# A change to a kernel

A Trainium2 kernel in raw Bass. Each change is traced through the code before it is run; then its result is given, and at the end why.

## The inputs

The reference program's inputs, by name, type and shape:

~~~text
x: float32 [4, 256, 128]
ctx_768: float32 [4, 512, 96]
g_xattn: float32 [2]
g_ffn: float32 [2]
L0_xattn_Wq: float32 [128, 128]
L0_xattn_bq: float32 [128]
L0_xattn_Wk: float32 [96, 128]
L0_xattn_bk: float32 [128]
L0_xattn_Wv: float32 [96, 128]
L0_xattn_bv: float32 [128]
L0_ffn_w_gate: float32 [352, 128]
L0_ffn_w_up: float32 [352, 128]
L0_ffn_w_down: float32 [128, 352]
L1_xattn_Wq: float32 [128, 128]
L1_xattn_bq: float32 [128]
L1_xattn_Wk: float32 [96, 128]
L1_xattn_bk: float32 [128]
L1_xattn_Wv: float32 [96, 128]
L1_xattn_bv: float32 [128]
L1_xattn_W1: float32 [128, 256]
L1_xattn_b1: float32 [256]
L1_xattn_W2: float32 [256, 128]
L1_xattn_b2: float32 [128]
L1_ffn_Wr: float32 [128, 8]
L1_ffn_W1: float32 [8, 128, 512]
L1_ffn_b1: float32 [8, 512]
L1_ffn_W2: float32 [8, 512, 128]
L1_ffn_b2: float32 [8, 128]
~~~

## The kernel

This version passes the check below. Parts that the changes do not touch are left out, as marked.

~~~python
from contextlib import ExitStack
import concourse.bass as bass
from concourse import mybir
ALU = mybir.AluOpType
ACT = mybir.ActivationFunctionType
AX_X = mybir.AxisListType.X
F32 = mybir.dt.float32
BF16 = mybir.dt.bfloat16
I32 = mybir.dt.int32
U32 = mybir.dt.uint32
P = 128
B, LQ, D = 4, 256, 128
LK, DT = 512, 96
NT = LQ // P
NC = LK // P
H, DH = 16, 8
HG, NG = 4, 4
FI = 352
QB = 16
E, F = 8, 512
T = B * LQ
TILES = T // P + E - 1
RING = 5
FC = F // P
REGION = T
EPS = 1e-5
Q_PARTS = [2, 1, 0, 1, 0, 0]
K_PARTS = [0, 1, 2, 0, 1, 0]
STACK = len(Q_PARTS) * DH
FILL = 112
# ... lines 31 to 38 stand in the diff
        (1.5, "w_norm"), (5.5, "s0"), (10.5, "w_magic"), (7.5, "v0"), (7.5, "pT0"), (11, "w_add"), (11, "pv0"),
        (14, "w_sub"), (13.5, "k1"), (13, "s1"), (14.5, "w_out"), (18, "k1_rest"), (17.5, "v1"), (15.5, "pT1"),
        (17.5, "k1_mid"), (17.5, "pv1"), (18, "w_turn"), (21.5, "k1_last"), (29.5, "k1_store")],
    "B": [
        (19.5, "b_stat"), (22, "b_ln"), (23, "xq_amax"), (23, "xq_inv"), (25, "xq_exp"), (25, "xq_magic"),
        (25, "xq_add"), (25, "xq_sub"), (28, "xqT"), (27.5, "b12"), (30, "gate0"), (32, "up0"), (35, "gate1"),
        (32.5, "hq_amax0"), (32.5, "hq_inv0"), (36, "up1"), (35.5, "hq_exp0"), (35.5, "hq_magic0"),
        (35.5, "hq_add0"), (35.5, "hq_sub0"), (38, "hq_amax1"), (38, "hq_inv1"), (41, "hq_exp1"), (41, "hq_magic1"),
        (41, "hq_add1"), (41.9, "hq_sub1"), (45, "hqT0"), (47, "down0"), (49, "hqT1"), (51, "down1"),
        (52.5, "c_stat"), (54, "c_ln"), (56, "cT"), (57, "q1"), (57, "q1_rest"), (59, "q1_mid"), (61, "q1_last"),
        (62.5, "q1_store")],
    "C": [
# ... lines 51 to 64 left out
        (132.5, "d_ln"), (135.5, "dT"), (137.5, "logit"), (137.5, "equal"), (137.5, "prefer"), (137.5, "first"),
        (137.5, "choose"), (138.5, "route"), (138.5, "gate"), (141, "rank"), (139.5, "dest")],
}
START = {"A": [0, 26, 58, 90], "B": [0, 32, 64, 96], "C": [0, 32, 64, 96]}
def in_order():
    steps = [(START[c][b] + s, i, b, n) for c in CHAINS for i, (s, n) in enumerate(CHAINS[c]) for b in range(B)]
    return [(b, n) for _, _, b, n in sorted(steps)]
ORDER = in_order()
def walk(shares):
    for b, name in ORDER:
        if name in shares:
            shares[name](b)
class Steps:
    def __init__(self, sem, names):
        self.sem, self.names, self.made = sem, names, 0
        self.at = {n: i + 1 for i, n in enumerate(names)}
        assert len(self.at) == len(names)
    def step(self, b, name):
        self.made += 1
        assert self.made == b * len(self.names) + self.at[name], (b, name, self.made)
        return self.sem, 1
    def after(self, b, name):
        return self.sem, b * len(self.names) + self.at[name]
# ... lines 88 to 93 left out
A_PE = ["ctxT", "k0", "aT", "q0"] + [f"{n}{t}" for t in range(NT) for n in ("s", "pT", "pv")]
A_ACT = ["ctxT", "k0", "a_ln0", "a_ln1", "aT", "q0"] + [f"{n}{t}" for t in range(NT) for n in ("p", "pT")]
# ... lines 96 to 101 left out
B_PE = ["xqT", "gate0", "up0", "gate1", "up1", "hqT0", "down0", "hqT1", "down1", "cT", "q1"]
B_ACT = ["xqT", "th0", "th1", "hqT0", "hqT1", "c_ln0", "c_ln1", "cT", "q1", "q1a"]
# ... lines 104 to 107 left out
SCORES = [f"s{g}_{i}" for g in range(NG) for i in range(8)]
GROUPS = [f"g{g}" for g in range(NG)]
SPLITS = [f"n{g}_{x}" for g in range(NG) for x in "arbc"]
UNITS = [f"e{g}_{i}" for g in range(NG) for i in range(8)]
T_PE = ["oT0", "oT1", "outT", "w1", "w2", "dT", "logit", "rank"]
T_DVE = (["orc0", "o0", "orc1", "o1", "x3"] + ln_names("d")
         + ["lmx", "leq", "lrank", "lfirst", "onehot", "lsub", "lsum", "pmax", "gate", "pos", "pick", "dest", "desti",
            "count"])
T_ACT = ["outT", "h0", "h1", "d_ln0", "d_ln1", "dT", "lexp"]
T_POOL = root_names("d") + ["tokens"]
def flamingo_kernel(nc, a):
    out = a["out"]
    with ExitStack() as ctx:
        def sb(name, shape, dt=F32):
            return ctx.enter_context(nc.sbuf_tensor(name, shape, dt))
        def pb(name, shape, dt=F32):
            return ctx.enter_context(nc.psum_tensor(name, shape, dt))
        def sem(name):
# ... lines 126 to 133 stand in the diff
        onesb = sb("onesb", [P, P], BF16)
        below = sb("below", [P, P], BF16)
        ones_rows = sb("ones_rows", [3, LK], BF16)
# ... lines 137 to 143 stand in the diff
        gains = sb("gains", [P, 4])
        wq0 = sb("wq0", [P, P])
        wk0 = sb("wk0", [DT + 1, P])
        wv0 = sb("wv0", [DT + 1, P])
# ... lines 148 to 161 left out
        w1s = sb("w1s", [P, RING * F])
# ... lines 163 to 168 left out
        x_in = sb("x_in", [P, B * LQ])
        ctxT = sb("ctxT", [DT + 1, LK])
# ... lines 171 to 175 left out
        v_all = sb("v_all", [P, B * NC * D])
# ... lines 177 to 195 left out
        x1_all = sb("x1_all", [P, B * LQ])
# ... lines 197 to 205 left out
        xqT = sb("xqT", [P, LQ])
# ... lines 207 to 215 left out
        qs = sb("qs", [ROWS, NG * HG * LQ], BF16)
        ks = sb("ks", [ROWS, NG * HG * LK], BF16)
        b_rows = ks[0:3, 0:E * (F + D)]
        nmx = sb("nmx", [P, NG * NT * HG])
        nmr = sb("nmr", [P, 2 * NG * NT * HG])
        nmp = sb("nmp", [P, NG * NT * 3 * HG], BF16)
        nmT = sb("nmT", [3 * HG, NG * LQ], BF16)
# ... lines 223 to 236 left out
        ou = sb("ou", [P, NG * LQ])
# ... lines 238 to 242 left out
        pay = sb("pay", [P, NT * PAY])
# ... lines 244 to 255 left out
        dest = sb("dest", [P, NT])
        desti = sb("desti", [P, NT], I32)
# ... lines 258 to 264 left out
        t_exp = sb("t_exp", [P, TILES])
        t_off = sb("t_off", [P, TILES])
        t_used = sb("t_used", [P, TILES])
        t_row = sb("t_row", [P, TILES])
# ... lines 269 to 275 stand in the diff
        ehT = pT[:, o + RING * P:o + RING * (P + F)]
# ... lines 277 to 287 stand in the diff
        psD = pb("psD", [P, 512])
        psG = pb("psG", [P, 512])
        psX = pb("psX", [P, 512])
        ape, aact = Steps(sem("a_pe"), A_PE), Steps(sem("a_act"), A_ACT)
# ... lines 292 to 306 left out
        tdve, tpool = Steps(sem("tail_dve"), T_DVE), Steps(sem("tail_pool"), T_POOL)
# ... lines 308 to 311 left out
        g_loaded, b_rows_loaded = sem("g_loaded"), sem("b_rows_loaded")
        ones_done, consts = sem("ones_done"), sem("consts")
        kp_stored, qp_stored = sem("kp_stored"), sem("qp_stored")
        qk_loaded = [sem(f"qk_loaded{g}") for g in range(NG)]
# ... lines 316 to 330 stand in the diff
        w1_slot_loaded = [sem(f"w1_slot_loaded{u}") for u in range(RING)]
        bias_dve2, b1_ready = sem("tile_bias_dve"), sem("tile_bias_ready")
        def r3(ap, n):
            return ap.rearrange("p (n i) -> p n i", n=n)
        def wide(ap, n):
            m = ap.shape[1]
            return ap.rearrange("p (m o) -> p m o", o=1).broadcast_to([ap.shape[0], m, n])
        def stacked(x, g, w, first=0, last=ROWS):
            return x[first:last, g * HG * w:(g + 1) * HG * w]
        block = ctx.enter_context(nc.Block())
        def load_ctx(sp, b):
            sp.dma_start(r3(ctx_in[:, :], NC), a["ctx_768"][b].rearrange("(c p) d -> p c d", p=P)
                         ).then_inc(ctx_loaded, 16)
        def store_parts(sp, b, dram, parts, w, stored):
            n, o = len(Q_PARTS), 0
            for k in range(3):
                sp.dma_start(dram[(b * n + o) * P:(b * n + o + 3 - k) * P, :].rearrange("(s p) m -> p s m", p=P),
                             parts[k]).then_inc(stored, 16)
                o += 3 - k
        def load_parts(sp, b, dst, dram, g, w):
# ... lines 351 to 371 stand in the diff
                if len(src.shape) == 1:
                    src = src.rearrange("(a d) -> a d", a=1) if dst.shape[0] == 1 else src.rearrange("(d a) -> d a", a=1)
                sp.dma_start(dst, src).then_inc(loaded, 16)
            load_ctx(sp, 0)
            load(wk0[0:DT, :], a["L0_xattn_Wk"], wk_loaded)
            load(wk0[DT:DT + 1, :], a["L0_xattn_bk"], wk_loaded)
            load(bq[:, 0:1], a["L0_xattn_bq"], wq_loaded)
            load(wv0[0:DT, :], a["L0_xattn_Wv"], wv_loaded)
            load(wv0[DT:DT + 1, :], a["L0_xattn_bv"], wv_loaded)
            sp.wait_ge(pad_ready, 1)
            for w, col in ((a["L0_ffn_w_gate"], 0), (a["L0_ffn_w_up"], FI)):
                r = 0
                while r < FI:
                    n = min(FI - r, P - (col + r) % P)
                    q, j = (col + r) % P, (col + r) // P
                    load(qw_in[q:q + n, j * D:(j + 1) * D], w[r:r + n, :], qw_loaded)
                    r += n
            load(qw_in[:, 6 * D:NQW], a["L0_ffn_w_down"], qw_loaded)
            load(gains[:, 0:2], a["g_xattn"].partition_broadcast(P), g_loaded)
            load(gains[:, 2:4], a["g_ffn"].partition_broadcast(P), g_loaded)
            load(wk1_in[0:DT, :], a["L1_xattn_Wk"], w1_loaded)
            load(wk1_in[DT:DT + 1, :], a["L1_xattn_bk"], w1_loaded)
            load(wq1_in, a["L1_xattn_Wq"], w1_loaded)
            load(bq1_in, a["L1_xattn_bq"], w1_loaded)
            load(wv1[0:DT, :], a["L1_xattn_Wv"], wv_loaded)
            load(wv1[DT:DT + 1, :], a["L1_xattn_bv"], wv_loaded)
            sp.wait_ge(*ape.after(0, "ctxT"))
            load_ctx(sp, 1)
            load(b12[:, 0:F], a["L1_ffn_b1"], b12_loaded)
            load(b12[:, F:F + D], a["L1_ffn_b2"], b12_loaded)
            load(r3(x_in[:, LQ:B * LQ], (B - 1) * NT), a["x"][1:B].rearrange("b (t p) d -> p (b t) d", p=P),
                 x_rest_loaded)
            load(ff_w1[:, :], a["L1_xattn_W1"], w_loaded)
            load(ff_b1[:, 0:1], a["L1_xattn_b1"][0:P], w_loaded)
            load(ff_b1[:, 1:2], a["L1_xattn_b1"][P:2 * P], w_loaded)
            load(ff_w2[:, :, :], a["L1_xattn_W2"].rearrange("(c p) d -> p c d", p=P), w_loaded)
            load(ff_b2[:, :], a["L1_xattn_b2"].partition_broadcast(P), w_loaded)
            load(wr[:, :], a["L1_ffn_Wr"], w_loaded)
            sp.wait_ge(ones_done, 1)
            sp.wait_ge(stacks_cleared, 2)
            sp.dma_start(r3(ks[FILL:ROWS, :], H),
                         ones_rows[:, :].rearrange("s (o m) -> s o m", o=1).broadcast_to([3, H, LK])
                         ).then_inc(ks_ones, 16)
            sp.dma_start(w2e[:, :].rearrange("p (e c d) -> p (e c) d", e=E, d=D),
                         a["L1_ffn_W2"].rearrange("e (c p) d -> p (e c) d", p=P)).then_inc(ew_loaded, 16)
            def ctxT(b):
                if 0 < b < B - 1:
                    sp.wait_ge(*ape.after(b, "ctxT"))
                    load_ctx(sp, b + 1)
            def k1_store(b):
                sp.wait_ge(*k1_parts.after(b, "k1c"))
                p = r3(k1p[:, :], 3)
                store_parts(sp, b, k_parts, (p, p[:, 0:2, :], p[:, 0:1, :]), LK, kp_stored)
            def q1_store(b):
                sp.wait_ge(*q1_parts.after(b, "q1c"))
                p = r3(q1p[:, :], 3)
                store_parts(sp, b, q_parts, (p, p[:, 1:3, :], p[:, 2:3, :]), LQ, qp_stored)
            def load_group(g):
                def f(b):
                    if g == 0:
                        sp.wait_ge(kp_stored, 48 * (b + 1))
                    if b:
                        sp.wait_ge(*scoresT.after(b - 1, f"e{g}_7"))
                    load_parts(sp, b, ks, k_parts, g, LK)
                    if g == 0:
                        sp.wait_ge(qp_stored, 48 * (b + 1))
                    load_parts(sp, b, qs, q_parts, g, LQ)
                return f
            def n_move(g):
                def f(b):
                    sp.wait_ge(*copied.after(b, f"g{g}"))
                    sp.dma_start(stacked(qs, g, LQ, FILL, ROWS),
                                 nmT[:, g * LQ:(g + 1) * LQ]).then_inc(nm_loaded[g], 16)
                return f
            def experts_in(b):
                if b == 0:
# ... lines 448 to 463 stand in the diff
            return nc.tensor.matmul(o, l, r, start=start, stop=stop, **k)
        def mm4(o, l, r, start=True, stop=True):
            for j in range(4):
                last = nc.tensor.matmul(o[32 * j:32 * j + 32, :], l[:, 32 * j:32 * j + 32], r, start=start, stop=stop,
# ... lines 468 to 473 left out
        def pe_steps(pe):
            s = {}
            def step(name):
                return lambda f: s.__setitem__(name, f)
            @step("ctxT")
            def _(b):
# ... lines 480 to 485 left out
                last.then_inc(*ape.step(b, "ctxT"))
            @step("k0")
            def _(b):
# ... lines 489 to 491 left out
                pe.wait_ge(*aact.after(b, "ctxT"))
                mm4(psD[:, :], wk0[:, :], ctxT[:, :]).then_inc(*ape.step(b, "k0"))
            @step("k1")
            def _(b):
# ... lines 496 to 498 left out
                mm4(psX[:, :], wk1[:, :], ctxT[:, :]).then_inc(*kv_pe.step(b, "k1"))
            for name, w in (("v0", wv0), ("v1", wv1)):
                @step(name)
                def _(b, name=name, w=w):
# ... lines 503 to 508 left out
                    for c in range(NC):
                        last = mm4(psX[:, c * D:(c + 1) * D], ctxT[:, c * P:(c + 1) * P], w[:, :])
                    last.then_inc(*kv_pe.step(b, name))
            @step("aT")
            def _(b):
                pe.wait_ge(*aact.after(b, "k0"))
                pe.wait_ge(*aact.after(b, "a_ln1"))
                transposes(psD, ln_a, NT).then_inc(*ape.step(b, "aT"))
            @step("q0")
            def _(b):
                if b == 0:
                    pe.wait_ge(wq_loaded, 32)
                pe.wait_ge(*aact.after(b, "aT"))
                mm4(psD[:, 0:LQ], wq0[:, :], lnT[:, :]).then_inc(*ape.step(b, "q0"))
            for t in range(NT):
                @step(f"s{t}")
                def _(b, t=t):
                    pe.wait_ge(*(aact.after(b, "q0") if t == 0 else adve.after(b, "x10")))
# ... lines 527 to 551 left out
            @step("xqT")
            def _(b):
# ... lines 554 to 556 left out
                transposes(psG, xq, NT).then_inc(*bpe.step(b, "xqT"))
            for t in range(NT):
                @step(f"gate{t}")
                def _(b, t=t):
                    if b == 0 and t == 0:
                        pe.wait_ge(set_act, 3)
                    pe.wait_ge(*(bact.after(b, "xqT") if t == 0 else bdve.after(b, "h0")))
                    mm4(psG[:, 0:FI], xqT[:, t * P:(t + 1) * P], guT[:, 0:FI]).then_inc(*bpe.step(b, f"gate{t}"))
                @step(f"up{t}")
                def _(b, t=t):
                    pe.wait_ge(*bdve.after(b, f"u{t}"))
                    mm4(psG[:, 0:FI], xqT[:, t * P:(t + 1) * P], guT[:, FI:2 * FI]).then_inc(*bpe.step(b, f"up{t}"))
# ... lines 569 to 584 left out
            @step("cT")
            def _(b):
                pe.wait_ge(*bact.after(b, "c_ln1"))
                transposes(psG, ln_c, NT).then_inc(*bpe.step(b, "cT"))
            @step("q1")
            def _(b):
                pe.wait_ge(*bact.after(b, "cT"))
                mm4(psG[:, 0:LQ], wq1[:, :], ln_cT[:, :]).then_inc(*bpe.step(b, "q1"))
            for g in range(NG):
# ... lines 594 to 643 left out
                def _(b, g=g):
# ... lines 645 to 647 left out
                    if g < NG - 1:
                        pe.wait_ge(*copied.after(b, f"g{g + 1}"))
                    elif b < B - 1:
# ... lines 651 to 660 left out
            for t in range(NT):
                @step(f"oT{t}")
                def _(b, t=t):
                    if t:
                        pe.wait_ge(*tdve.after(b, "o0"))
                    else:
                        pe.wait_ge(*ou_ready.after(b, "g3"))
                        if b:
                            pe.wait_ge(*tdve.after(b - 1, "count"))
                        else:
                            pe.wait_ge(*kv_act.after(B - 1, "v1"))
                    for g in range(NG):
                        last = nc.tensor.transpose(psX[:, g * P:(g + 1) * P],
                                                   ou[:, g * LQ + t * P:g * LQ + (t + 1) * P], ident[:, :])
                    last.then_inc(*tpe.step(b, f"oT{t}"))
            @step("outT")
            def _(b):
                pe.wait_ge(*tdve.after(b, "o1"))
# ... lines 679 to 696 left out
            def _(b):
                pe.wait_ge(*tact.after(b, "d_ln1"))
                for t in range(NT):
                    last = nc.tensor.transpose(psX[:, t * P:(t + 1) * P], pay[:, t * PAY:t * PAY + D], ident[:, :])
# ... lines 701 to 708 left out
            def _(b):
                pe.wait_ge(*tdve.after(b, "lsub"))
# ... lines 711 to 718 left out
        def slot(x, u, w):
            u = u % RING
# ... lines 721 to 725 left out
        def turn_bank(k):
            return (psD[:, 0:P], psX[:, 0:P])[k % 2]
        def down_bank(k):
            return (psC[:, 0:D], psG[:, 0:D])[k % 2]
# ... lines 730 to 736 stand in the diff
        def pe_up(pe, k):
            pe.wait_ge(e_xT, k + 1)
            pe.wait_ge(w1_slot_loaded[k % RING], 16 * (k // RING) + 16)
            if k >= 2:
# ... lines 741 to 745 left out
        def pe_down(pe, k, e):
            if k >= 2:
                pe.wait_ge(e_out, k - 1)
            mm(down_bank(k), onesb[0:3, :], b_rows[:, bass.ds(e * (F + D) + F, D)], True, False)
            for c in range(FC):
                pe.wait_ge(e_act, FC * k + c + 1)
                last = mm(down_bank(k), slot(ehT, k, F)[:, c * P:(c + 1) * P], w2e[:, bass.ds(e * F + c * D, D)], False,
# ... lines 753 to 755 left out
        def _(pe):
# ... lines 757 to 759 left out
            def v1(b):
                if b == 0:
                    pe.wait_ge(consts, CONSTS)
# ... lines 763 to 773 left out
            pe.wait_ge(plan_dve, PLAN)
# ... lines 775 to 792 left out
        def act_steps(act):
            s = {}
            def step(name):
                return lambda f: s.__setitem__(name, f)
# ... lines 797 to 810 left out
            def _(b):
                act_ln(act, b, "d", 3, lambda t: pay[:, t * PAY + D:t * PAY + 2 * D],
                       lambda t: pay[:, t * PAY:t * PAY + D], tact, tpool)
            for name, dst in (("ctxT", ctxT[0:DT, :]), ("k0", k0T[:, :])):
                @step(name)
                def _(b, name=name, dst=dst):
                    act.wait_ge(*ape.after(b, name))
                    if name == "ctxT" and b:
# ... lines 819 to 847 left out
            @step("aT")
            def _(b):
                act.wait_ge(*ape.after(b, "aT"))
                nc.scalar.copy(lnT[:, :], psD[:, 0:LQ]).then_inc(*aact.step(b, "aT"))
            @step("q0")
            def _(b):
                act.wait_ge(*ape.after(b, "q0"))
                if b == 0:
                    act.wait_ge(bqs_ready, 1)
                nc.scalar.activation(q0T[:, :], psD[:, 0:LQ], ACT.Identity, bias=bqs[:, 0:1],
                                     scale=float(D) ** -0.5).then_inc(*aact.step(b, "q0"))
            for t in range(NT):
# ... lines 860 to 869 left out
                @step(f"gate{t}")
                def _(b, t=t):
                    act.wait_ge(*bpe.after(b, f"gate{t}"))
# ... lines 873 to 890 left out
            @step("xqT")
            def _(b):
                act.wait_ge(*bpe.after(b, "xqT"))
                nc.scalar.copy(xqT[:, :], psG[:, 0:LQ]).then_inc(*bact.step(b, "xqT"))
            @step("cT")
            def _(b):
                act.wait_ge(*bpe.after(b, "cT"))
                nc.scalar.copy(ln_cT[:, :], psG[:, 0:LQ]).then_inc(*bact.step(b, "cT"))
# ... lines 899 to 909 left out
            for g in range(NG):
# ... lines 911 to 922 left out
                                             ACT.Exp).then_inc(*probs.step(b, f"e{g}_{i}"))
                @step(f"values{g}")
                def _(b, g=g):
                    act.wait_ge(*values.after(b, f"g{g}"))
# ... lines 927 to 933 stand in the diff
                act.wait_ge(*tpe.after(b, "outT"))
                nc.scalar.copy(oT[:, :], psX[:, 0:LQ]).then_inc(*tact.step(b, "outT"))
            @step("w1")
            def _(b):
# ... lines 938 to 946 left out
            def _(b):
                act.wait_ge(*tdve.after(b, "lsub"))
                nc.scalar.activation(lexp[:, :], lsub[:, :], ACT.Exp).then_inc(*tact.step(b, "lexp"))
            return s
        def w1_load(act, k):
            e = act.value_load(exp_i[0:1, bass.ds(k, 1)], min_val=0, max_val=E - 1)
            act.dma_start(slot(w1s, k, F), a["L1_ffn_W1"][bass.ds(e, 1)].rearrange("o d f -> (o d) f")
                          ).then_inc(w1_slot_loaded[k % RING], 16)
        def act_tile(act, k):
# ... lines 956 to 960 left out
            if k + RING < TILES:
                w1_load(act, k + RING)
        @block.scalar
        def _(act):
            def load(dst, src, loaded):
                act.dma_start(dst, src).then_inc(loaded, 16)
            load(r3(x_in[:, 0:LQ], NT), a["x"][0].rearrange("(t p) d -> p t d", p=P), x_loaded)
            load(wq0[:, :], a["L0_xattn_Wq"], wq_loaded)
            s = act_steps(act)
            v0_step = s["v0"]
            def v0_and_constants(b):
# ... lines 972 to 974 left out
                v0_step(b)
                if b == 0:
                    act.wait_ge(w1_loaded, 64)
                    for dst, src in ((wk1[:, :], wk1_in), (wq1[:, :], wq1_in), (bq1_row, bq1_in)):
# ... lines 979 to 984 stand in the diff
                w1_load(act, k)
            nc.scalar.activation(th[:, 0:1], gains[:, 0:1], ACT.Gelu)
            act.wait_ge(b1_ready, 1)
            for k in range(TILES):
# ... lines 989 to 997 left out
        def quant_shares(dve, s, names, steps, pool, p, src, n, o, before=None):
# ... lines 999 to 1014 left out
            def exponent(b):
                dve.wait_ge(*pool.after(b, f"{p}_norm"))
                nc.vector.tensor_scalar(exp.bitcast(I32), norm.bitcast(I32), 0x7F800000, None,
# ... lines 1018 to 1029 left out
        def dve_steps(dve):
            s = {}
            def step(name):
                return lambda f: s.__setitem__(name, f)
# ... lines 1034 to 1042 left out
            for t in range(NT):
# ... lines 1044 to 1061 left out
                @step(f"gate{t}")
# ... lines 1063 to 1078 left out
                def _(b, t=t):
                    dve.wait_ge(*tpe.after(b, f"oT{t}"))
                    o = psX[:, :].rearrange("p (h e) -> p h e", e=32)
                    nc.vector.reciprocal(orc[:, t * H:(t + 1) * H].rearrange("p (h o) -> p h o", o=1),
                                         o[:, :, DH:DH + 1]).then_inc(*tdve.step(b, f"orc{t}"))
                    dve.wait_ge(*tdve.after(b, f"orc{t}"))
                    nc.vector.tensor_tensor(r3(o1[:, t * D:(t + 1) * D], H), o[:, :, 0:DH],
                                            wide(orc[:, t * H:(t + 1) * H], DH), ALU.mult).then_inc(*tdve.step(b, f"o{t}"))
# ... lines 1087 to 1119 left out
            def _(b):
# ... lines 1121 to 1123 left out
                w_step(nc.vector.tensor_tensor(w_norm.rearrange("p (n i) -> p n i", i=QB), w3, wide(w_inv, QB), ALU.mult))
            @step("w_magic")
            def _(b):
                if b:
                    return
                w_step(nc.vector.tensor_scalar(w_exp.bitcast(I32), w_norm.bitcast(I32), 0x7F800000, None,
# ... lines 1130 to 1142 left out
            def _(b):
                if b:
                    return
                w_step(nc.vector.tensor_tensor(w_add.rearrange("p (n i) -> p n i", i=QB),
                                               w_add.rearrange("p (n i) -> p n i", i=QB), wide(w_scale, QB), ALU.mult))
# ... lines 1148 to 1161 left out
            for g in range(NG):
# ... lines 1163 to 1178 left out
            pv = r3(pay[:, :], NT)
            lg = r3(psX[:, 0:NT * E], NT)
            def done(i, b, x):
                i.then_inc(*tdve.step(b, x))
                dve.wait_ge(*tdve.after(b, x))
            @step("w2")
            def _(b):
# ... lines 1186 to 1192 stand in the diff
            def _(b):
                dve_stat(dve, b, tdve, "d", lambda t: pay[:, t * PAY + D:t * PAY + 2 * D], 3)
            @step("logit")
            def _(b):
                dve.wait_ge(*tpe.after(b, "logit"))
                nc.vector.tensor_reduce(lmx[:, :], lg, AX_X, ALU.max).then_inc(*tdve.step(b, "lmx"))
            @step("equal")
            def _(b):
                dve.wait_ge(*tdve.after(b, "lmx"))
                nc.vector.tensor_tensor(r3(leq[:, :], NT), lg, wide(lmx[:, :], E),
                                        ALU.is_ge).then_inc(*tdve.step(b, "leq"))
            @step("prefer")
            def _(b):
                if b == 0:
                    dve.wait_ge(consts, CONSTS)
                dve.wait_ge(*tdve.after(b, "leq"))
                nc.vector.tensor_tensor(lrank[:, :], leq[:, :], first_w[:, :],
                                        ALU.mult).then_inc(*tdve.step(b, "lrank"))
            @step("first")
            def _(b):
                dve.wait_ge(*tdve.after(b, "lrank"))
                nc.vector.tensor_reduce(lfirst[:, :], r3(lrank[:, :], NT), AX_X,
                                        ALU.max).then_inc(*tdve.step(b, "lfirst"))
            @step("choose")
            def _(b):
                dve.wait_ge(*tdve.after(b, "lfirst"))
                nc.vector.tensor_tensor(r3(onehot[:, :], NT), r3(lrank[:, :], NT), wide(lfirst[:, :], E),
                                        ALU.is_equal).then_inc(*tdve.step(b, "onehot"))
                nc.vector.tensor_tensor(r3(lsub[:, :], NT), lg, wide(lmx[:, :], E),
                                        ALU.subtract).then_inc(*tdve.step(b, "lsub"))
            @step("route")
            def _(b):
                dve.wait_ge(*tact.after(b, "lexp"))
                nc.vector.tensor_reduce(lsum[:, :], r3(lexp[:, :], NT), AX_X, ALU.add).then_inc(*tdve.step(b, "lsum"))
            @step("gate")
            def _(b):
                dve.wait_ge(*tdve.after(b, "lsum"))
                done(nc.vector.reciprocal(pmax[:, :], lsum[:, :]), b, "pmax")
                nc.vector.tensor_scalar(pv[:, :, 2 * D:2 * D + 1], pmax[:, :].rearrange("p (t o) -> p t o", o=1),
                                        tg[:, 3:4], None, ALU.mult).then_inc(*tdve.step(b, "gate"))
            @step("rank")
            def _(b):
                dve.wait_ge(*tpe.after(b, "rank"))
                done(nc.vector.tensor_tensor(pos[:, :], psX[:, 0:NT * E], count[:, :], ALU.add), b, "pos")
# ... lines 1237 to 1243 stand in the diff
            return s
        def dve_turned(dve, k):
            dve.wait_ge(e_turned, k + 1)
            nc.vector.tensor_copy(slot(xgT, k, P), turn_bank(k)).then_inc(e_xT, 1)
        def dve_tile(dve, k):
            u = k % RING
# ... lines 1250 to 1252 left out
            if k >= RING:
                dve.wait_ge(out_scattered[u], 16 * (k // RING))
            nc.vector.scalar_tensor_tensor(eo[:, u * D:(u + 1) * D], down_bank(k),
                                           xg[:, u * PAY + 2 * D:u * PAY + 2 * D + 1],
                                           xg[:, u * PAY + D:u * PAY + 2 * D], ALU.mult, ALU.add).then_inc(e_out, 1)
        @block.vector
        def _(dve):
            dve.memset(pay[:, :], 0.0)
            dve.memset(ones_rows[:, :], 1.0).then_inc(ones_done, 1)
            nc.vector.memset(ctxT[DT:DT + 1, :], 1.0).then_inc(v_pad, 1)
# ... lines 1263 to 1273 left out
            def b12(b):
                b12_step(b)
                if b == 0:
# ... lines 1277 to 1280 left out
                    dve.wait_ge(consts, CONSTS)
# ... lines 1282 to 1286 left out
            def plan(i, wait=True):
                pn[0] += 1
                i.then_inc(plan_dve, 1)
                if wait:
                    dve.wait_ge(plan_dve, pn[0])
            dve.wait_ge(*tdve.after(B - 1, "count"))
# ... lines 1293 to 1296 left out
            ends = tile_end[:, :].rearrange("p (o e) -> p o e", o=1).broadcast_to([P, TILES, E])
            sizes = n_tiles[:, :].rearrange("p (o e) -> p o e", o=1).broadcast_to([P, TILES, E])
            plan(nc.vector.tensor_tensor(r3(passed[:, :], TILES), ends, r3(tile_no[:, :], TILES), ALU.is_le))
            plan(nc.vector.tensor_tensor(r3(skipped[:, :], TILES), r3(passed[:, :], TILES), sizes, ALU.mult))
            plan(nc.vector.tensor_reduce(t_off[:, :], r3(skipped[:, :], TILES)[:, :, 0:E - 1], AX_X, ALU.add), False)
            plan(nc.vector.tensor_reduce(t_exp[:, :], r3(passed[:, :], TILES)[:, :, 0:E - 1], AX_X, ALU.add), False)
            plan(nc.vector.tensor_scalar(t_used[:, :].rearrange("p (k o) -> p k o", o=1),
                                         r3(passed[:, :], TILES)[:, :, E - 1:E], -1.0, 1.0, ALU.mult, ALU.add))
            plan(nc.vector.tensor_tensor(t_row[:, :], r3(tile_no[:, :], TILES)[:, :, 0:1].rearrange("p k o -> p (k o)"),
                                         t_off[:, :], ALU.subtract), False)
            plan(nc.vector.tensor_copy(exp_i[:, 0:TILES], t_exp[:, :]))
            plan(nc.vector.scalar_tensor_tensor(t_row2[:, :], t_exp[:, :], float(REGION // P), t_row[:, :], ALU.mult,
                                                ALU.add))
            plan(nc.vector.scalar_tensor_tensor(t_row3[:, :], t_row2[:, :], -float(E * REGION // P), t_used[:, :],
                                                ALU.add, ALU.mult))
            plan(nc.vector.tensor_scalar(exp_i[:, TILES:2 * TILES], t_row3[:, :], float(P), float(E * REGION), ALU.mult,
                                         ALU.add))
            tiles = t_exp[:, :].rearrange("p (k o) -> p k o", o=1).broadcast_to([P, TILES, E])
            nc.vector.tensor_tensor(r3(t_is[:, :], TILES), tiles, r3(exp_no[:, :], TILES), ALU.is_equal
                                    ).then_inc(bias_dve2, 1)
            dve.wait_ge(bias_dve2, 2)
            nc.vector.tensor_tensor(b1_pick.rearrange("p (k c e) -> p k c e", k=TILES, c=FC),
                                    t_is[:, :].rearrange("p (k o e) -> p k o e", k=TILES, o=1
                                                         ).broadcast_to([P, TILES, FC, E]),
                                    b1T[:, :].rearrange("p (o c e) -> p o c e", o=1, c=FC
                                                        ).broadcast_to([P, TILES, FC, E]), ALU.mult
# ... lines 1323 to 1330 left out
        def pool_rstd(pool, b, p, n, steps, dsteps):
            if b == 0 and p == "a":
                pool.wait_ge(consts, CONSTS)
# ... lines 1334 to 1356 left out
        def pool_norm(pool, b, steps, dsteps, p, src, n, o=0):
            pool.wait_ge(*dsteps.after(b, f"{p}_inv"))
            nc.gpsimd.tensor_tensor(q_norm[:, o:o + n].rearrange("p (n i) -> p n i", i=QB),
                                    src.rearrange("p (n i) -> p n i", i=QB), wide(q_inv[:, o // QB:(o + n) // QB], QB),
                                    ALU.mult).then_inc(*steps.step(b, f"{p}_norm"))
        def pool_out(pool, b, steps, dsteps, p, dst, n, o=0):
            pool.wait_ge(*dsteps.after(b, f"{p}_sub"))
            nc.gpsimd.tensor_tensor(dst.rearrange("p (n i) -> p n i", i=QB),
                                    q_add[:, o:o + n].rearrange("p (n i) -> p n i", i=QB),
                                    wide(q_scale[:, o // QB:(o + n) // QB], QB),
                                    ALU.mult).then_inc(*steps.step(b, f"{p}_out"))
        def pool_steps(pool):
            s = {}
            def step(name):
                return lambda f: s.__setitem__(name, f)
# ... lines 1372 to 1401 left out
            def _(b):
                if b:
                    pool.wait_ge(*bpe.after(b - 1, "xqT"))
# ... lines 1405 to 1415 left out
            for g in range(NG):
                @step(f"n_split{g}")
                def _(b, g=g):
                    m = r3(nmx[:, g * NT * HG:(g + 1) * NT * HG], NT)
                    r = r3(nmr[:, g * NT * HG:(g + 1) * NT * HG], NT)
# ... lines 1421 to 1436 left out
            def _(b):
                pool.wait_ge(*bdve.after(b, "x21"))
                if b:
                    pool.wait_ge(*tdve.after(b - 1, "x3"))
                else:
                    pool.wait_ge(set_dve, 2)
                nc.gpsimd.tensor_tensor(r3(x2b[:, :], NT), r3(x2[:, b * LQ:(b + 1) * LQ], NT),
                                        ff_b2g[:, :].rearrange("p (o d) -> p o d", o=1).broadcast_to([P, NT, D]),
                                        ALU.add).then_inc(*x2b_ready.step(b, "x2b"))
            @step("d_stat")
            def _(b):
                pool_rstd(pool, b, "d", 3, tpool, tdve)
# ... lines 1449 to 1464 stand in the diff
            def const(i):
                i.then_inc(consts, 1)
                pool.wait_ge(consts, len(made) + 1)
                made.append(1)
            made = []
            nc.gpsimd.memset(qw_in[:, 5 * D:6 * D], 0.0).then_inc(pad_ready, 1)
            const(nc.gpsimd.memset(ident[:, :], 0.0))
            const(nc.gpsimd.affine_select(out=ident[:, :], in_=ident[:, :], compare_op=ALU.not_equal, fill=1.0, base=0,
                                          pattern=[[-1, P]], channel_multiplier=1))
            const(nc.gpsimd.tensor_copy(identb[:, :], ident[:, :]))
            const(nc.gpsimd.memset(ones[:, :], 1.0))
            const(nc.gpsimd.memset(onesb[:, :], 1.0))
            const(nc.gpsimd.affine_select(out=below[:, :], in_=onesb[:, :], compare_op=ALU.is_gt, fill=0.0, base=0,
                                          pattern=[[1, P]], channel_multiplier=-1))
            const(nc.gpsimd.memset(neg_half[:, :], -0.5))
            const(nc.gpsimd.memset(eps_t[:, :], EPS))
            const(nc.gpsimd.memset(neg_one[:, :], -1.0))
            const(nc.gpsimd.iota(first_w[:, :], [[0, NT], [-1, E]], base=E, channel_multiplier=0,
                                 allow_small_or_imprecise_dtypes=True))
            const(nc.gpsimd.iota(region_base[:, :], [[0, NT], [REGION, E]], base=0, channel_multiplier=0,
                                 allow_small_or_imprecise_dtypes=True))
            const(nc.gpsimd.iota(token_id[:, :], [[P, B * NT]], base=0, channel_multiplier=1))
            const(nc.gpsimd.iota(tile_no[:, :], [[1, TILES], [0, E]], base=0, channel_multiplier=0,
# ... lines 1488 to 1529 stand in the diff
        'L1_ffn_Wr', 'L1_ffn_W1', 'L1_ffn_b1', 'L1_ffn_W2', 'L1_ffn_b2']
def kernel(**inputs):
    import numpy as np
    import concourse.bacc as bacc
    from concourse.bass_utils import run_bass_kernel_spmd
    nc = bacc.Bacc("TRN2", target_bir_lowering=False, num_devices=1)
    arrays, aps = {}, {}
    for name in _INS:
        v = np.ascontiguousarray(inputs[name])
        arrays[f"in_{name}"] = v
        aps[name] = nc.dram_tensor(f"in_{name}", v.shape, mybir.dt.from_np(v.dtype), kind="ExternalInput").ap()
    aps["out"] = nc.dram_tensor("out_rows", (T, D), F32, kind="ExternalOutput").ap()
    flamingo_kernel(nc, aps)
    r = run_bass_kernel_spmd(nc, [arrays], core_ids=[0])
    return r.results[0]["out_rows"].reshape(B, LQ, D)
~~~

## The check

Each version is built for the chip and then run in the instruction-level simulator with its race detector on. The run must end, and the outputs must be finite and agree with the reference within bounds. A version can fail by a data race, a semaphore race, a deadlock, NaN or inf, wrong values, a read of memory that it has not written, or a refusal by the build. The simulator fills memory that was never written with NaN and refuses most reads of bytes that still belong to an earlier tile.

## Change 1, to the kernel above

~~~diff
--- before.py
+++ after.py
@@ -31,8 +31,9 @@
 ROWS = FILL + 3
 FIRST = FILL - STACK
 PAY = 2 * D + 4
-IDW = 16
-CLEAR = 5
+BLANKS = 13
+BLANK_AT = [(0, "s0"), (0, "pT0"), (0, "s1"), (0, "pT1"), (0, "xqT"), (0, "gate0"), (0, "gate1"), (0, "hqT0"),
+            (0, "hqT1"), (0, "cT"), (1, "aT"), (1, "q0"), (1, "s0")]
 CHAINS = {
     "A": [
         (-5.5, "ctxT"), (-3.5, "k0"), (-2.5, "a_stat"), (-1, "a_ln"), (1, "aT"), (0.5, "w_scale"), (3.5, "q0"),
@@ -126,8 +127,7 @@
             return ctx.enter_context(nc.semaphore(name))
         q_parts = nc.dram_tensor("q_parts", (B * len(Q_PARTS) * P, LQ), BF16, kind="Internal").ap()
         k_parts = nc.dram_tensor("k_parts", (B * len(K_PARTS) * P, LK), BF16, kind="Internal").ap()
-        row_dram = nc.dram_tensor("row_dram", (T + P, PAY), F32, kind="Internal").ap()
-        slot_token = nc.dram_tensor("slot_token", (E * REGION + P, IDW), I32, kind="Internal").ap()
+        row_dram = nc.dram_tensor("row_dram", (E * REGION + P, PAY), F32, kind="Internal").ap()
         ident = sb("ident", [P, P])
         identb = sb("identb", [P, P], BF16)
         ones = sb("ones", [P, P])
@@ -137,7 +137,6 @@
         neg_half = sb("neg_half", [P, NT])
         eps_t = sb("eps_t", [P, NT])
         neg_one = sb("neg_one", [P, NT])
-        token_now = sb("token_now", [P, NT * IDW], I32)
         first_w = sb("first_w", [P, NT * E])
         region_base = sb("region_base", [P, NT * E])
         token_id = sb("token_id", [P, B * NT], I32)
@@ -269,7 +268,6 @@
         t_row2 = sb("t_row2", [P, TILES])
         t_row3 = sb("t_row3", [P, TILES])
         exp_i = sb("exp_i", [P, 2 * TILES], I32)
-        ids = sb("ids", [P, TILES], I32)
         xg = pT[:, 0:RING * PAY]
         o = RING * (PAY + D)
         xgT = pT[:, o:o + RING * P]
@@ -277,11 +275,10 @@
         b1_pick = pT[:, o + RING * (P + F):o + RING * (P + F) + TILES * FC * E]
         eo = pT[:, RING * PAY:RING * (PAY + D)]
         tg = sb("tg", [P, 4])
-        NONE = (E * REGION + P) * IDW // (CLEAR * P)
-        no_token = ou[:, 0:NONE].bitcast(I32)
-        zero_rows = ou[:, NG * LQ - PAY:NG * LQ]
+        blank = ou[:, 0:PAY]
+        TOKEN = 2 * D + 1
         PLAN = 14
-        CONSTS = 16
+        CONSTS = 15
         psA = pb("psA", [P, 2 * 512])
         psB = pb("psB", [P, 2 * 512])
         psC = pb("psC", [P, 512])
@@ -316,15 +313,13 @@
         ks_ones, pad_ready, v_pad = sem("ks_ones"), sem("pad_ready"), sem("v_pad")
         stacks_cleared = sem("stacks_cleared")
         nm_loaded = [sem(f"nm_loaded{g}") for g in range(NG)]
-        table_cleared, ids_scattered, rows_stored = sem("table_cleared"), sem("ids_scattered"), sem("rows_stored")
+        blank_ready, rows_blank, rows_scattered = sem("blank_ready"), sem("rows_blank"), sem("rows_scattered")
         set_dve, set_act, set_pe = sem("set_dve"), sem("set_act"), sem("set_pe")
         w_dve, bias_dve, tg_ready, perm_ready, bq1_ready, bqs_ready = (sem("w_dve"), sem("bias_dve"), sem("tg_ready"),
                                                                        sem("perm_ready"), sem("bq1_ready"),
                                                                        sem("bqs_ready"))
         plan_dve = sem("plan_dve")
-        first_ids_loaded = [sem(f"ids_loaded{k}") for k in range(RING)]
-        ids_loaded = [sem("middle_ids_loaded"), sem("last_ids_loaded")]
-        rows_gathered = [sem(f"rows_gathered{u}") for u in range(RING)]
+        rows_loaded = [sem(f"rows_loaded{u}") for u in range(RING)]
         out_scattered = [sem(f"out_scattered{u}") for u in range(RING)]
         e_turned, e_up, e_down = sem("e_turned"), sem("e_up"), sem("e_down")
         e_xT, e_act, e_out = sem("e_xT"), sem("e_act"), sem("e_out")
@@ -351,21 +346,21 @@
             n = len(Q_PARTS)
             src = dram[b * n * P:(b + 1) * n * P, :].rearrange("(r h) m -> r h m", h=H)[:, g * HG:(g + 1) * HG, :]
             sp.dma_start(r3(stacked(dst, g, w, FIRST, FILL), HG), src).then_inc(qk_loaded[g], 16)
-        def load_ids(eng):
+        def load_rows(sp):
             def row_of(k):
-                return eng.value_load(exp_i[0:1, bass.ds(k + TILES, 1)], min_val=0, max_val=E * REGION)
-            def load(k, row, loaded):
-                eng.dma_start(ids[:, bass.ds(k, 1)], slot_token[bass.ds(row, P), 0:1],
-                              allow_slow_non_contiguous=True).then_inc(loaded, 16)
-            eng.wait_ge(plan_dve, PLAN)
+                return sp.value_load(exp_i[0:1, bass.ds(k + TILES, 1)], min_val=0, max_val=E * REGION)
+            def load(k, row):
+                sp.dma_start(xg[:, (k % RING) * PAY:(k % RING + 1) * PAY], row_dram[bass.ds(row, P), :]
+                             ).then_inc(rows_loaded[k % RING], 16)
+            sp.wait_ge(plan_dve, PLAN)
             rows = {k: row_of(k) for k in range(RING)}
-            eng.wait_ge(ids_scattered, 16 * B * NT)
-            for k in rows:
-                load(k, rows[k], first_ids_loaded[k])
-            middle = RING + (TILES - RING) // 2
-            for part, (first, last) in enumerate(((RING, middle), (middle, TILES))):
-                with eng.Fori(first, last) as k:
-                    load(k, row_of(k), ids_loaded[part])
+            sp.wait_ge(rows_scattered, 16 * B * NT)
+            for k in range(RING):
+                load(k, rows[k])
+            for k in range(RING, TILES):
+                row = row_of(k)
+                sp.wait_ge(out_scattered[k % RING], 16 * (k // RING))
+                load(k, row)
         @block.sync
         def _(sp):
             def load(dst, src, loaded):
@@ -448,16 +443,12 @@
                     sp.wait_ge(bias_dve, 4)
                     for s, part in enumerate((b12a, b12b, b12c)):
                         sp.dma_start(b_rows[s:s + 1, :], part).then_inc(b_rows_loaded, 16)
-            def dest(b):
-                sp.wait_ge(*tdve.after(b, "gate"))
-                sp.dma_start(row_dram[b * LQ:(b + 1) * LQ, :].rearrange("(t p) c -> p t c", t=NT),
-                             r3(pay[:, :], NT)).then_inc(rows_stored, 16)
-            shares = {"ctxT": ctxT, "k1_store": k1_store, "q1_store": q1_store, "up0": experts_in, "dest": dest}
+            shares = {"ctxT": ctxT, "k1_store": k1_store, "q1_store": q1_store, "up0": experts_in}
             for g in range(NG):
                 shares[f"load{g}"] = load_group(g)
                 shares[f"n_move{g}"] = n_move(g)
             walk(shares)
-            load_ids(sp)
+            load_rows(sp)
             for u in range(RING):
                 sp.wait_ge(out_scattered[u], 16 * (TILES // RING))
         def mm(o, l, r, start=True, stop=True, **k):
@@ -730,7 +721,7 @@
         def tile_expert(pe, k):
             return pe.value_load(exp_i[0:1, bass.ds(k, 1)], min_val=0, max_val=E - 1)
         def pe_turn(pe, k):
-            pe.wait_ge(rows_gathered[k % RING], 16 * (k // RING) + 16)
+            pe.wait_ge(rows_loaded[k % RING], 16 * (k // RING) + 16)
             if k >= 2:
                 pe.wait_ge(e_xT, k - 1)
             nc.tensor.transpose(turn_bank(k), slot(xg, k, PAY)[:, 0:D], ident[:, :]).then_inc(e_turned, 1)
@@ -927,7 +918,7 @@
                     if g == 0 and b:
                         act.wait_ge(*tpe.after(b - 1, "oT1"))
                     if g == 0 and b == 0:
-                        act.wait_ge(table_cleared, 16 * (CLEAR + 1))
+                        act.wait_ge(rows_blank, 16 * BLANKS)
                     nc.scalar.copy(ou[:, g * LQ:(g + 1) * LQ], psC[:, 0:LQ]).then_inc(*ou_ready.step(b, f"g{g}"))
             @step("outT")
             def _(b):
@@ -979,6 +970,20 @@
                         nc.scalar.copy(dst.rearrange("p (d h) -> p d h", h=H),
                                        src.rearrange("p (h d) -> p d h", h=H)).then_inc(perm_ready, 1)
             s["v0"] = v0_and_constants
+            def blank_first(n, b_at, name):
+                then = s[name]
+                def f(b):
+                    if b == b_at:
+                        if n == 0:
+                            act.wait_ge(blank_ready, 1)
+                        rows = row_dram[n * BLOCK:(n + 1) * BLOCK, :].rearrange("(n p) c -> p n c", p=P)
+                        act.dma_start(rows, blank.rearrange("p (o c) -> p o c", o=1).broadcast_to([P, BLOCK // P, PAY])
+                                      ).then_inc(rows_blank, 16)
+                    then(b)
+                s[name] = f
+            BLOCK = (E * REGION + P) // BLANKS
+            for n, (b_at, name) in enumerate(BLANK_AT):
+                blank_first(n, b_at, name)
             walk(s)
             act.wait_ge(plan_dve, PLAN)
             for k in range(RING):
@@ -1186,7 +1191,7 @@
                 dve.wait_ge(*tpe.after(b, "w2"))
                 dve.wait_ge(*x2b_ready.after(b, "x2b"))
                 if b:
-                    dve.wait_ge(rows_stored, 16 * b)
+                    dve.wait_ge(rows_scattered, 16 * NT * b)
                 done(nc.vector.scalar_tensor_tensor(pv[:, :, D:2 * D], r3(psX[:, 0:LQ], NT), tg[:, 1:2],
                                                     r3(x2b[:, :], NT), ALU.mult, ALU.add), b, "x3")
             @step("d_stat")
@@ -1237,7 +1242,7 @@
                 done(nc.vector.tensor_tensor(pick[:, :], pos[:, :], onehot[:, :], ALU.mult), b, "pick")
                 done(nc.vector.tensor_reduce(dest[:, :], r3(pick[:, :], NT), AX_X, ALU.add), b, "dest")
                 if b:
-                    dve.wait_ge(ids_scattered, 16 * NT * b)
+                    dve.wait_ge(rows_scattered, 16 * NT * b)
                 nc.vector.tensor_copy(desti[:, :], dest[:, :]).then_inc(*tdve.step(b, "desti"))
                 nc.vector.tensor_tensor(count[:, :], psX[:, 2 * E:4 * E], count[:, :],
                                         ALU.add).then_inc(*tdve.step(b, "count"))
@@ -1449,16 +1454,17 @@
             @step("logit")
             def _(b):
                 if b:
-                    pool.wait_ge(ids_scattered, 16 * NT * b)
-                nc.gpsimd.tensor_copy(r3(token_now[:, :], NT), wide(token_id[:, b * NT:(b + 1) * NT], IDW)).then_inc(*tpool.step(b, "tokens"))
+                    pool.wait_ge(rows_scattered, 16 * NT * b)
+                nc.gpsimd.tensor_copy(r3(pay[:, :].bitcast(I32), NT)[:, :, TOKEN:TOKEN + 1],
+                                      token_id[:, b * NT:(b + 1) * NT].rearrange("p (t o) -> p t o", o=1)).then_inc(*tpool.step(b, "tokens"))
             @step("dest")
             def _(b):
                 pool.wait_ge(*tpool.after(b, "tokens"))
                 pool.wait_ge(*tdve.after(b, "desti"))
                 for t in range(NT):
-                    nc.gpsimd.indirect_dma_start(slot_token[:, :],
+                    nc.gpsimd.indirect_dma_start(row_dram[:, :],
                                                  bass.IndirectOffsetOnAxis(desti[:, t:t + 1].bitcast(U32), 0),
-                                                 token_now[:, t * IDW:(t + 1) * IDW], None).then_inc(ids_scattered, 16)
+                                                 pay[:, t * PAY:(t + 1) * PAY], None).then_inc(rows_scattered, 16)
             return s
         @block.gpsimd
         def _(pool):
@@ -1488,42 +1494,23 @@
                                  allow_small_or_imprecise_dtypes=True))
             const(nc.gpsimd.iota(exp_no[:, :], [[0, TILES], [1, E]], base=0, channel_multiplier=0,
                                  allow_small_or_imprecise_dtypes=True))
-            const(nc.gpsimd.memset(zero_rows, 0.0))
-            const(nc.gpsimd.iota(no_token, [[0, NONE]], base=T, channel_multiplier=0))
-            cleared = slot_token.rearrange("(k p n) o -> k p (n o)", k=CLEAR, p=P)
-            for k in range(CLEAR):
-                pool.dma_start(cleared[k], no_token).then_inc(table_cleared, 16)
-            pool.dma_start(row_dram[T:T + P, :], zero_rows).then_inc(table_cleared, 16)
+            const(nc.gpsimd.memset(blank, 0.0))
+            nc.gpsimd.iota(blank[:, TOKEN:TOKEN + 1].bitcast(I32), [[0, 1]], base=T, channel_multiplier=0
+                           ).then_inc(blank_ready, 1)
             s = pool_steps(pool)
             first_dest = s["dest"]
             def dest(b):
                 if b == 0:
-                    pool.wait_ge(table_cleared, 16 * (CLEAR + 1))
+                    pool.wait_ge(rows_blank, 16 * BLANKS)
                 first_dest(b)
             s["dest"] = dest
             walk(s)
-            pool.wait_ge(rows_stored, 16 * B)
-            def gather(k):
-                u = k % RING
-                nc.gpsimd.indirect_dma_start(xg[:, u * PAY:(u + 1) * PAY], None, row_dram[:, :],
-                                             bass.IndirectOffsetOnAxis(ids[:, k:k + 1].bitcast(U32), 0)
-                                             ).then_inc(rows_gathered[u], 16)
-            for k in range(RING):
-                pool.wait_ge(first_ids_loaded[k], 16)
-                gather(k)
             for k in range(TILES):
                 u = k % RING
                 pool.wait_ge(e_out, k + 1)
-                nc.gpsimd.indirect_dma_start(out, bass.IndirectOffsetOnAxis(ids[:, k:k + 1].bitcast(U32), 0),
-                                             eo[:, u * D:(u + 1) * D], None, bounds_check=T - 1,
-                                             oob_is_err=False).then_inc(out_scattered[u], 16)
-                middle = RING + (TILES - RING) // 2
-                if k == 0:
-                    pool.wait_ge(ids_loaded[0], 16 * (middle - RING))
-                if k + RING == middle:
-                    pool.wait_ge(ids_loaded[1], 16 * (TILES - middle))
-                if k + RING < TILES:
-                    gather(k + RING)
+                token = xg[:, u * PAY + TOKEN:u * PAY + TOKEN + 1].bitcast(U32)
+                nc.gpsimd.indirect_dma_start(out, bass.IndirectOffsetOnAxis(token, 0), eo[:, u * D:(u + 1) * D], None,
+                                             bounds_check=T - 1, oob_is_err=False).then_inc(out_scattered[u], 16)
 _INS = ['x', 'ctx_768', 'g_xattn', 'g_ffn', 'L0_xattn_Wq', 'L0_xattn_bq', 'L0_xattn_Wk', 'L0_xattn_bk', 'L0_xattn_Wv',
         'L0_xattn_bv', 'L0_ffn_w_gate', 'L0_ffn_w_up', 'L0_ffn_w_down', 'L1_xattn_Wq', 'L1_xattn_bq', 'L1_xattn_Wk',
         'L1_xattn_bk', 'L1_xattn_Wv', 'L1_xattn_bv', 'L1_xattn_W1', 'L1_xattn_b1', 'L1_xattn_W2', 'L1_xattn_b2',
~~~

### Trace

1. The hunks, in order.
 - Constants: `IDW`/`CLEAR` go; `BLANKS = 13` and a 13-entry `BLANK_AT` arrive.
 - DRAM: `row_dram` becomes (E*REGION+P, PAY); `slot_token` goes.
 - SBUF: `token_now` and `ids` go; `blank = ou[:, 0:PAY]` replaces `no_token` and `zero_rows`; `TOKEN = 2*D+1`; `CONSTS` 16 to 15.
 - Semaphores: `blank_ready`, `rows_blank`, `rows_scattered`, `rows_loaded[u]` replace the table, ids, stored and gathered ones.
 - SP: `load_ids` becomes `load_rows`; the `dest` share goes.
 - PE: `pe_turn` waits on `rows_loaded`.
 - ACT: `values0` waits on `rows_blank`; 13 blank stores are wrapped around existing steps.
 - DVE: the x3 and desti waits use `rows_scattered`.
 - Pool: tokens go into `pay`; the scatter goes to `row_dram`; blank is set up; the tail has no gathers and takes its index from `xg`.

2. Sizes. D=128, PAY=260, TOKEN=257, T=1024, REGION=1024, TILES=15. `row_dram` has 8320 rows. 8320/13 = 640 = 5*128, so `BLOCK // P` is 5. The blocks are 0..639 up to 7680..8319 and cover every row. Destination and source are both [128,5,260]; the repeated step is on the source, which the Trainium skill's DMA page allows as a broadcast. SBUF use only shrinks.

3. Does CONSTS = 15 match? Calls to `const`: ident 2, identb 3, ones 4, onesb 5, below 6, neg_half 7, eps 8, neg_one 9, first_w 10, region_base 11, token_id 12, tile_no 13, exp_no 14, blank 15. The `iota` that follows increments `blank_ready`, not `consts`. It matches. The blank memset is waited on inside `const` before the iota rewrites column 257, so the two writes are ordered.

4. Which blank store is issued first, and is `blank_ready` waited for? Only n==0 waits. ORDER keys for b=0: s0 5.5, pT0 7.5, s1 13, pT1 15.5, xqT 28, gate0 30, gate1 35, hqT0 45, hqT1 49, cT 56. For b=1 (start 26): aT 27, q0 29.5, s0 31.5. n=0 is the earliest. The wrapper for (1,"s0") holds the (0,"s0") wrapper in `then`; each acts only for its own b, and `n` is a parameter, so nothing binds late. The ACT steps aT, q0, gate{t}, xqT and cT are printed; those for s{t}, pT{t} and hqT{t} are left out, so their keys cannot be confirmed here.

5. Can ou be overwritten while stores read it? The first ou write is `values0` at b=0, after `act.wait_ge(rows_blank, 16 * BLANKS)` = 208, the sum of all 13. Columns 256..259 of `blank` belong to g=1, which the same ACT stream writes after g=0. Could the wait come before a store is issued? The last store is at cT, key 56. The C line holding the values is left out, but its scores need `qp_stored`, fed by q1_store at 62.5 after cT, so the stores are issued earlier. No cycle is seen. Pool raises `blank_ready` before its walk, so ACT's s0 wait is met.

6. Blank against scatter on the same `row_dram` bytes: Pool's `dest` at b=0 waits `rows_blank` 208 before its first scatter. All blank writes have then landed, and token rows replace blanks. This closes the DRAM write-after-write question.

7. `pay` contents. Columns 0:D come from ACT d_ln, D:2D from DVE x3, 256 from DVE gate, 257 from Pool tokens, 258..259 from `dve.memset(pay[:, :], 0.0)`. Can Pool's b=0 token write cross the memset? Pool's step `d_stat` comes earlier in its stream and takes `tdve` as its statistics semaphore; the wait line inside `pool_rstd` is left out. `pool_norm` shows the same shape of argument for other steps. The later DVE statistic is behind the memset on a strict FIFO queue, and the memset is tens of steps older. The x3 write of `pay` also follows it on the DVE, behind its wait on `x2b_ready`, which Pool raises after waiting for the DVE's later `x21`. No race is visible.

8. Is the scatter behind every writer? Pool waits `tpool.after(b, "tokens")` and `tdve.after(b, "desti")`. desti follows gate, x3 and rank on DVE; rank follows logit and dT on PE, and dT waited `tact d_ln1`. All columns are covered. Gate writes columns 256/516 while tokens writes 257/517: concurrent but disjoint bytes.

9. Reuse of `pay` at b=1. DVE x3 waits `rows_scattered` 32, the full sum of two scatters. Pool tokens wait 32 too; Pool had issued dest of b=0 before. ACT's d_ln comes after x3 through its statistics. `desti` is rewritten after the 32 as well. Can a later scatter's increments fill the sum? Scatter b needs desti b, issued after all these waits, so no. At b=3 the waits are for 96; the final total is 128.

10. Token copy: I32 to I32, values below 1024, exact. After that only DMAs of equal dtype carry it, so a subnormal bit pattern is kept. PE reads columns 0:D, DVE reads 128:257; neither takes 257 as a float.

11. Tail on SP. `row_of(k)` reads `exp_i` column k+15 after `plan_dve` 14. An unused tile gives 8192, rows 8192..8319, all blank. A used tile gives 128*(8e + position), inside the expert's region; unfilled rows are blank with token 1024, beyond `bounds_check=T - 1`, so skipped. Nothing unwritten is read. SP then waits `rows_scattered` 128, which also follows `rows_blank` through Pool.

12. Is `xg`, a part of `pT`, still in use when tiles 0..4 load? The removed gathers had waits of their own. Now `plan_dve` 14 follows `tdve count` of the last batch, behind rank on PE, which is behind the oT transposes waiting `ou_ready g3`; that copy waited the last values matmuls, the readers of pT. Closed by that chain.

13. Ring. k=0: PE waits `rows_loaded[0]` 16, turns; DVE makes eo; Pool waits e_out 1 and scatters with the index at column 257 of slot 0. k=5: SP waits `out_scattered[0]` 16, so index, eo and DVE reads of slot 0 are over; it loads, PE waits 32. k=14: slot 4, SP waits 32, PE waits 48. Increments on one slot never overlap with the previous wait. DVE overwrites eo after `out_scattered[u]`, and finally SP waits 48 per slot. The Pool tail needs only e_out, so SP's blocking creates no cycle; w1 loads are on ACT.

14. Legality. The index operand is [P,1] U32 inside a wider fp32 row, 4-byte aligned; column offset u*260+257 is inside 1300. SP's dynamic DRAM slice has a static width of 128 rows, with `max_val` 8192 and 8320 rows. The `value_load` results for k ≥ 5 are used one at a time, five are held at first as before. The Pool DMA does no PSUM access.

15. Weighing. Counts, slots and reuse waits all agree. The riskiest new access is Pool's token index read from `xg` against SP's reload of the slot, closed by `sp.wait_ge(out_scattered[k % RING], 16 * (k // RING))`. What remains open is left-out text: ACT keys s0, pT0, hqT0 and the `pool_rstd` wait. The forecast is that the version passes.

Verdict before the run: it passes the check (chance of passing: 85 in 100).

### Result

The version passed the check. It also gave the right result on a Trainium2 chip.

## Why change 1 passed

A near version deadlocked:

~~~text
DeadlockException: Deadlock detected!
simulate(): machine quiescent with 16 timeline(s) still parked — deadlock:
  Core 0: PL is stuck at I-5372 (EventSemaphore, just before kernel.py:1342): consts (Sem148) is 15 and must be >= 16. Everything found on this core that adds to it has run; PL I-5368 (Memset, kernel.py:1497) is the last in program order.
  Core 0: DVE is stuck at I-4316 (TensorReduce, kernel.py:1052): a_pe (Sem100)
~~~

From that version to this one:

~~~diff
--- before.py
+++ after.py
@@ -279,5 +279,5 @@
         TOKEN = 2 * D + 1
         PLAN = 14
-        CONSTS = 16
+        CONSTS = 15
         psA = pb("psA", [P, 2 * 512])
         psB = pb("psB", [P, 2 * 512])
~~~

The easiest place to break this version is the constant count. Each `const(...)` in the Pool block does `i.then_inc(consts, 1)`. Recounted from the printed calls, the rewritten block makes 15: nine from `ident` through `neg_one`, then `first_w`, `region_base`, `token_id`, `tile_no`, `exp_no`, and the memset of `blank`. The `iota` after it increments `blank_ready`. The old block ended with two `const` calls, `zero_rows` and `no_token`, so 16. `CONSTS = 15` keeps waits such as `pool.wait_ge(consts, CONSTS)` in `pool_rstd` reachable.

The near version differs only in `CONSTS = 16`. Its message fits exactly: `consts` is 15 and must be >= 16, everything that adds to it has run, and the last adder in program order is a Pool Memset, by count likely `nc.gpsimd.memset(blank, 0.0)`. Pool parks, and the other engines park likely behind it; DVE is seen waiting on `a_pe`. The rule comes from the code and the message: a wait above the sum of all increments is never met.

The data path holds too: Pool waits for `16 * BLANKS` before its first scatter, and SP waits for `out_scattered[k % RING]` before refilling a slot whose column `TOKEN` is the scatter's index.

The trace in hindsight. The forecast was right. Step 3 decided it: it counts 15 `const` calls and sees that the added `iota` signals `blank_ready`, which settles the value of `CONSTS`, the one line in which the deadlocked near version differs. The recounts agree: 8320 rows in 13 blocks of 640, waits of 208, 32, 96 and 128, and slot waits of 32 and 48 at k=14. Step 4 left open the ACT keys `s0`, `pT0` and `hqT0`, and step 7 rested on left-out lines of `pool_rstd`; step 5 rested partly on the left-out C chain. The pass settles these for the simulator, and the separate chip run gave the right result. Step 15 ranked the slot reload as riskiest; that access holds, while the near run tested the count. The near version on a chip: not run.

To carry over. When a change adds, removes or redirects setup instructions that increment a shared semaphore, recount the increments against the constant its waits use, leaving out any instruction that signals another semaphore.
